# A change to a kernel

A Trainium2 kernel in raw Bass. Each change is traced through the code before it is run; then its result is given, and at the end why.

## The inputs

From the reference program:

~~~python
kernel_name = 'mk_decoder_preln_d2_seqx_r4_13de55'
~~~

The reference program's inputs, by name, type and shape:

~~~text
x: float32 [2, 512, 256]
ctx_1024: float32 [2, 1024, 256]
L0_attn_Wq: float32 [256, 256]
L0_attn_bq: float32 [256]
L0_attn_Wk: float32 [256, 256]
L0_attn_bk: float32 [256]
L0_attn_Wv: float32 [256, 256]
L0_attn_bv: float32 [256]
L0_attn_Wo: float32 [256, 256]
L0_attn_bo: float32 [256]
L0_xattn_Wq: float32 [256, 256]
L0_xattn_bq: float32 [256]
L0_xattn_Wk: float32 [256, 256]
L0_xattn_bk: float32 [256]
L0_xattn_Wv: float32 [256, 256]
L0_xattn_bv: float32 [256]
L0_xattn_Wo: float32 [256, 256]
L0_xattn_bo: float32 [256]
L0_ffn_gate_w: float32 [256, 8]
L0_ffn_w_gate: float32 [8, 256, 512]
L0_ffn_w_up: float32 [8, 256, 512]
L0_ffn_w_down: float32 [8, 512, 256]
L0_ffn_ws_gate: float32 [256, 512]
L0_ffn_ws_up: float32 [256, 512]
L0_ffn_ws_down: float32 [512, 256]
L1_attn_Wqkv: float32 [256, 768]
L1_attn_Wout: float32 [256, 256]
L1_xattn_Wq: float32 [256, 512]
L1_xattn_Wk: float32 [256, 512]
L1_xattn_Wv: float32 [256, 512]
L1_xattn_Wo: float32 [512, 256]
L1_xattn_bo: float32 [256]
L1_ffn_W1: float32 [8, 256, 1024]
L1_ffn_b1: float32 [8, 1024]
L1_ffn_W2: float32 [8, 1024, 256]
L1_ffn_b2: float32 [8, 256]
~~~

## The kernel

This version passes the check below. Parts that the changes do not touch are left out, as marked.

~~~python
import numpy as np
from contextlib import ExitStack, contextmanager
import concourse.bass as bass
from concourse import mybir
FP32 = mybir.dt.float32
BF16 = mybir.dt.bfloat16
FP32R = mybir.dt.float32r
I32 = mybir.dt.int32
U32 = mybir.dt.uint32
ALU = mybir.AluOpType
ACT = mybir.ActivationFunctionType
AX = mybir.AxisListType
P = 128
B, S, E = 2, 512, 256
CTX = 1024
N = B * S
NT = N // P
ST = S // P
CT = CTX // P
KE = E // P
H, D = 16, 16
G = H // 4
VW = 32
# ... lines 24 to 26 left out
ROWS = D * len(Q_ROWS)
MAX_ROWS = 2
H1, D1 = 8, 64
# ... lines 30 to 32 left out
TABLE_SET = "natural_log_exp_and_others"
class Scope:
    def __init__(self, nc, ctx, tag):
        self.nc, self.ctx, self.tag, self.sems = nc, ctx, tag, []
    def sb(self, name, shape, dt=FP32):
        return self.ctx.enter_context(self.nc.sbuf_tensor(f"{self.tag}_{name}", shape, dt))
    def ps(self, name, shape=(P, 512), dt=FP32):
        return self.ctx.enter_context(self.nc.psum_tensor(f"{self.tag}_{name}", list(shape), dt))
    def sem(self, name):
        s = self.ctx.enter_context(self.nc.semaphore(f"{self.tag}_{name}"))
        self.sems.append(s)
        return s
@contextmanager
def stage(nc, tag):
    with ExitStack() as ctx:
        s = Scope(nc, ctx, tag)
        yield s
        for sem in s.sems:
            nc.gpsimd.sem_clear(sem)
        nc.all_engine_barrier()
class Pair:
    def __init__(self, hi, lo):
        self.hi, self.lo = hi, lo
    def __getitem__(self, key):
        return Pair(self.hi[key], self.lo[key])
    def rearrange(self, *a, **k):
        return Pair(self.hi.rearrange(*a, **k), self.lo.rearrange(*a, **k))
def matmul3(nc, out, a, b, start, stop):
    nc.tensor.matmul(out, a.hi, b.hi, start=start, stop=False)
    nc.tensor.matmul(out, a.hi, b.lo, start=False, stop=False)
    return nc.tensor.matmul(out, a.lo, b.hi, start=False, stop=stop)
def chain_of(engine, sem):
    n = [0]
    def link(ins):
        n[0] += 1
        ins.then_inc(sem, 1)
        engine.wait_ge(sem, n[0])
# ... lines 70 to 77 left out
        made, high_done = s.sem("made"), s.sem("high_done")
        with nc.Block() as block:
            @block.sync
            def _(sp):
                sp.dma_start(R.x[:, :, :], A["x"].rearrange("b (t p) e -> p (b t) e", p=P)).then_inc(x_in, 16)
                for b in range(B):
                    sp.dma_start(ctx_tok[:, b * CT:(b + 1) * CT, :],
                                 A["ctx_1024"][b].rearrange("(t p) e -> p t e", p=P)).then_inc(ctx_in[b], 16)
                sp.dma_start(R.rope[:, :, :, :], A["rope"].rearrange("c (t p) d -> p c t d", p=P)).then_inc(w_in, 16)
                sp.wait_ge(w_in, 16)
                sp.wait_ge(x_in, 16)
# ... lines 89 to 112 left out
            def _(pe):
                pe.wait_ge(ident_ready, 1)
                for n, (b, k, q) in enumerate(banks):
                    pe.wait_ge(ctx_in[b], 16)
                    if n >= 4:
                        pe.wait_ge(evacuated, n - 3)
                    for i in range(4):
                        last = nc.tensor.transpose(tp[n % 4][:, i * P:(i + 1) * P],
                                                   ctx_tok[:, b * CT + 4 * q + i, k * P:(k + 1) * P], R.ident[:, :])
                    last.then_inc(transposed, 1)
            @block.vector
            def _(dve):
                for n, (b, k, q) in enumerate(banks):
                    dve.wait_ge(high_done, n + 1)
                    part = R.ctxT[:, k, b * CTX + q * 512:b * CTX + (q + 1) * 512]
                    nc.vector.tensor_tensor(part.lo, tp[n % 4][:, :], part.hi.bitcast(FP32), ALU.subtract)\
                        .then_inc(evacuated, 1)
            @block.scalar
            def _(act):
                nc.scalar.preload_act_table_set(TABLE_SET)
                for n, (b, k, q) in enumerate(banks):
                    act.wait_ge(transposed, n + 1)
                    nc.scalar.activation(R.ctxT[:, k, b * CTX + q * 512:b * CTX + (q + 1) * 512].hi,
                                         tp[n % 4][:, :], ACT.Copy).then_inc(high_done, 1)
def stage_norm(nc, R, tag, loads=(), padded=None, splits=()):
# ... lines 138 to 142 left out
        step, var_ready, rs_step, rs_ready = s.sem("step"), s.sem("var"), s.sem("rs_step"), s.sem("rs")
        normed, transposed, high_done, evac = s.sem("normed"), s.sem("transposed"), s.sem("high_done"), s.sem("evac")
# ... lines 145 to 149 left out
            def _(pool):
                if padded is not None:
                    nc.gpsimd.memset(padded[:, :, :], 0.0).then_inc(zeroed, 1)
            @block.sync
            def _(sp):
                if padded is not None:
                    sp.wait_ge(zeroed, 1)
                for dst, src in loads:
                    sp.dma_start(dst, src, allow_slow_non_contiguous=True).then_inc(weights_in, 16)
                if loads:
                    sp.wait_ge(weights_in, 16 * len(loads))
# ... lines 161 to 204 left out
            def _(pe):
                for n, (k, q) in enumerate(banks):
                    for i in range(4):
                        pe.wait_ge(normed, 4 * q + i + 1)
                        last = nc.tensor.transpose(tp[n][:, i * P:(i + 1) * P],
                                                   R.xn[:, 4 * q + i, k * P:(k + 1) * P], R.ident[:, :])
                    last.then_inc(transposed, 1)
def stage_project(nc, R, tag, m, kind, wq, wk, wv, bq=None, bk=None, bv=None):
    cross = kind == "cross"
    src, kt_n = (R.ctxT, CT) if cross else (R.xnT, ST)
    keys = kt_n * P
    chunks = [(b, w, k, c) for b in range(B) for w, n in (("q", 1), ("k", keys // 512))
              for c in range(n) for k in range(KE)]
# ... lines 218 to 223 left out
        feat = [s.ps(f"feat{i}") for i in range(4)]
        vps = [s.ps(f"v{i}") for i in range(2)]
        tok = [s.ps(f"tok{i}") for i in range(2)]
        if n_tok:
            qk = s.sb("qk", [P, n_tok, E])
# ... lines 229 to 232 left out
        v_mm, v_evac = s.sem("v_mm"), s.sem("v_evac")
        feat_ready, high_ready, rest_ready, rest_used = (s.sem(n) for n in ("feat", "high", "rest", "rest_used"))
        dve_step, middle_ready, stored, ones, reduced = (s.sem(n) for n in (
            "dve_step", "middle_ready", "stored", "ones", "reduced"))
# ... lines 237 to 386 left out
def stage_attend(nc, R, tag, m, kind):
# ... lines 388 to 390 left out
    GR = B * G
    QPG = 1 if window else kt_n // 2
    UPG = 4 * QPG
    units = GR * UPG
    cols = 7 * P if window else 1024
    rows = ROWS if yat else ROWS + MAX_ROWS
    PR = 8
    NS, NA = (3, 2) if yat else (2, 1)
    AHEAD = 2 if window else 1
    MU = 8 if window else 32
    LAG = 6 if yat else 4
# ... lines 402 to 404 left out
    with stage(nc, f"{tag}a") as s:
        qst = s.sb("qst", [ROWS + MAX_ROWS, H, S], BF16)
        kst = s.sb("kst", [ROWS + MAX_ROWS, H, keys], BF16)
        probs = s.sb("probs", [P, PR, 1024])
        lnb = s.sb("lnb", [P, 3, 1024]) if yat else None
        den, rec, accs = (s.sb(n, [P, 2, 512]) for n in ("den", "rec", "accs"))
        sc = [s.ps(f"sc{i}", [P, 1024]) for i in range(NS)]
        acc = [s.ps(f"acc{i}") for i in range(NA)]
        if not yat:
            mxs = [s.ps(f"mxs{i}") for i in range(2)]
            mxt = s.ps("mxt")
            mx = s.sb("mx", [P, 2, ST, 4, 2])
            mxm = s.sb("mxm", [P, 2, ST, 4])
            neg = s.sb("neg", [4, MAX_ROWS, S], BF16)
        stack_in = [s.sem(f"stack_in{g}") for g in range(G)]
        scores_ready, probs_ready, pv_done = s.sem("scores_ready"), s.sem("probs_ready"), s.sem("pv_done")
        ln_done, rec_done, once_done, ones = s.sem("ln_done"), s.sem("rec_done"), s.sem("once_done"), s.sem("ones")
        den_ready, den_ln, den_rec, step, acc_free, acc_in = (s.sem(n) for n in (
            "den_ready", "den_ln", "den_rec", "step", "acc_free", "acc_in"))
        max_mm, max_red, max_done, max_t, neg_step, neg_ready = (s.sem(n) for n in (
            "max_mm", "max_red", "max_done", "max_t", "neg_step", "neg_ready"))
        placed = [s.sem(f"placed{i}") for i in range(2)]
        def after(u):
            g = u // UPG - 1
            return g if g >= 0 and u % UPG == min(6 if yat else 4, UPG - 1) else None
# ... lines 430 to 436 left out
        with nc.Block() as block:
# ... lines 438 to 467 left out
            def _(pool):
                nc.gpsimd.memset(m.vaug[:, :, :, D:VW], 1.0).then_inc(ones, 1)
                if not yat:
                    pool.wait_ge(ones, 1)
                    nc.gpsimd.memset(kst[ROWS:ROWS + MAX_ROWS, :, :], 1.0).then_inc(ones, 1)
            @block.tensor
            def _(pe):
                def stacks(gr):
                    pe.wait_ge(stack_in[gr % G], 16 * loads_per_group * (gr // G + 1))
                def max_unit(mu):
# ... lines 478 to 492 left out
                    else:
                        h, qt, half = 4 * (gr % G) + i // 8, i // 2 % 4, i % 2
# ... lines 495 to 502 left out
                def scores(u):
                    gr, kp = u // UPG, u % UPG // 4
# ... lines 505 to 518 left out
                    else:
                        for i in range(2):
                            kt = 2 * kp + i
# ... lines 522 to 524 left out
                def pv(quad, piece):
                    gr, kp = quad // QPG, quad % QPG
# ... lines 527 to 533 left out
                    if window:
                        for kt in ([piece] if piece == 0 else [piece - 1, piece]):
                            at = base[kt] + (P if kt < piece else 0)
# ... lines 537 to 541 left out
                    else:
                        i, kt = piece // 2, 2 * kp + piece // 2
# ... lines 544 to 567 left out
            def _(act):
                nc.scalar.preload_act_table_set(TABLE_SET)
                def weights(u):
# ... lines 571 to 573 left out
                    nc.scalar.activation(probs[:, u % PR, 0:cols], sc[u % NS][:, 0:cols], ACT.Exp,
                                         scale=float(D) ** -0.5).then_inc(probs_ready, 1)
# ... lines 576 to 583 left out
                def sums(gr):
                    act.wait_ge(den_ready, gr + 1)
                    nc.scalar.activation(rec[:, gr % 2, :], den[:, gr % 2, :], ACT.Ln).then_inc(den_ln, 1)
                    act.wait_ge(den_ln, gr + 1)
                    nc.scalar.activation(rec[:, gr % 2, :], rec[:, gr % 2, :], ACT.Exp, scale=-1.0).then_inc(den_rec, 1)
# ... lines 589 to 597 left out
            def _(dve):
                link = chain_of(dve, step)
                def max_unit(mu):
# ... lines 601 to 603 left out
                    if window:
                        j, half = i // 2, i % 2
                        if half == 0:
                            nc.vector.tensor_reduce(out=out[:, 0, j, 0:1], in_=ps[:, P:2 * P], op=ALU.max, axis=AX.X)
                            ins = nc.vector.tensor_reduce(out=out[:, 1, j, 0:1], in_=ps[:, 2 * P:4 * P], op=ALU.max,
                                                          axis=AX.X)
# ... lines 610 to 617 left out
                def max_halves(gr):
# ... lines 619 to 621 left out
                    else:
                        nc.vector.tensor_tensor(mxm[:, gr % 2], mx[:, gr % 2, :, :, 0], mx[:, gr % 2, :, :, 1], ALU.max)\
                            .then_inc(max_done, 1)
                def max_rows(gr):
                    dve.wait_ge(max_t, gr + 1)
                    if gr >= 1:
                        dve.wait_ge(placed[(gr - 1) % 2], 16 * MAX_ROWS * ((gr - 1) // 2 + 1))
                    high, mid = (neg[:, i, :] for i in range(MAX_ROWS))
                    nc.vector.tensor_scalar(high, mxt[0:4, :], -1.0, None, ALU.mult).then_inc(neg_step, 1)
                    dve.wait_ge(neg_step, gr + 1)
                    nc.vector.scalar_tensor_tensor(out=mid, in0=mxt[0:4, :], scalar=-1.0, in1=high, op0=ALU.mult,
                                                   op1=ALU.subtract).then_inc(neg_ready, 1)
                def weights(u):
                    dve.wait_ge(rec_done, u + 1)
                    nc.vector.scalar_tensor_tensor(out=lnb[:, u % 3, :], in0=sc[u % NS][:, :], scalar=1.0,
                                                   in1=lnb[:, u % 3, :], op0=ALU.add, op1=ALU.mult).then_inc(once_done, 1)
                    dve.wait_ge(once_done, u + 1)
                    if u >= PR:
                        dve.wait_ge(pv_done, (u - PR) // 4 + 1)
                    nc.vector.scalar_tensor_tensor(out=probs[:, u % PR, :], in0=sc[u % NS][:, :], scalar=1.0,
                                                   in1=lnb[:, u % 3, :], op0=ALU.add, op1=ALU.mult).then_inc(probs_ready, 1)
                def sums_before(gr):
                    a, d = accs[:, gr % 2, :], den[:, gr % 2, :]
                    dve.wait_ge(pv_done, (gr + 1) * QPG)
                    nc.vector.tensor_copy(a, acc[gr % NA][:, :]).then_inc(acc_free, 1)
                    dve.wait_ge(acc_free, gr + 1)
                    if yat:
                        link(nc.vector.stream_shuffle(d, a, [D + i % D for i in range(VW)]))
                        nc.vector.tensor_scalar_add(d, d, 1e-6).then_inc(den_ready, 1)
                    else:
                        nc.vector.stream_shuffle(d, a, [D + i % D for i in range(VW)]).then_inc(den_ready, 1)
                def sums_after(gr):
                    a, d, r = accs[:, gr % 2, :], den[:, gr % 2, :], rec[:, gr % 2, :]
                    dve.wait_ge(den_rec, gr + 1)
# ... lines 656 to 693 left out
def stage_out(nc, R, tag, outT, w, bias):
    with stage(nc, f"{tag}o") as s:
        ps = [s.ps(f"y{i}") for i in range(NT)]
        ready, added = s.sem("ready"), s.sem("added")
        with nc.Block() as block:
            @block.tensor
            def _(pe):
                for t in range(NT):
                    b, at = t // ST, t % ST * P
                    for g in range(G):
                        last = nc.tensor.matmul(ps[t][:, 0:E], outT[b][:, g, at:at + P], w[:, g, :],
                                                start=g == 0, stop=bias is None and g == G - 1)
                    if bias is not None:
                        last = nc.tensor.matmul(ps[t][:, 0:E], R.ones_row[:, :], bias[:, :], start=False, stop=True)
                    last.then_inc(ready, 1)
            @block.vector
            def _(dve):
                for t in range(NT):
                    dve.wait_ge(ready, t + 1)
                    nc.vector.tensor_tensor(R.x[:, t, :], R.x[:, t, :], ps[t][:, 0:E], ALU.add).then_inc(added, 1)
def attention16(nc, A, R, tag, kind, wq, wk, wv, wo, bq=None, bk=None, bv=None, bo=None):
    keys = CTX if kind == "cross" else S
    with ExitStack() as ctx:
        m = Resident()
        def sb(name, shape, dt=FP32, ctx=ctx):
            return ctx.enter_context(nc.sbuf_tensor(f"{tag}_{name}", shape, dt))
        m.vaug = sb("vaug", [P, B * keys // P, H, VW])
        m.outT = [R.xn[:, :, :].rearrange("p (g a) e -> p g (a e)", g=G), sb("out1", [P, G, S])[:, :, :]]
        m.q_dram, m.k_dram = ([nc.dram_tensor(f"{tag}_{n}_parts{b}", (PARTS, E, t), BF16, kind="Internal").ap()
                               for b in range(B)] for n, t in (("q", S), ("k", keys)))
        w_out = sb("wo", [P, G, E])
        wo_j = wo.rearrange("(g j d) n -> j d g n", g=G, j=4)
        loads = [(w_out[VW * j:VW * j + D, :, :], wo_j[j]) for j in range(4)]
        b_out = None
        if bo is not None:
            b_out = sb("bo", [1, E])
            loads.append((b_out[:, :], bo.rearrange("(a n) -> a n", a=1)))
        with ExitStack() as projection:
            w = [Pair(*(sb(n + part, [P, KE, E], FP32R, projection) for part in "hl")) for n in ("wq", "wk", "wv")]
            bias = []
            for n, a in (("bq", bq), ("bk", bk)):
                t = None
                if a is not None:
                    t = sb(n, [P, KE] if kind == "cross" else [P, E], FP32, projection)
                    loads.append((t[:, :], a.rearrange("(m p) -> p m", p=P) if kind == "cross" else a.partition_broadcast(P)))
                bias.append(t)
            if bv is not None:
                bias.append(sb("bv", [P, E], FP32, projection))
                loads.append((bias[2][:, :], bv.partition_broadcast(P)))
            with ExitStack() as whole:
                w_full = [sb(n, [P, KE, E], FP32, whole) for n in ("wq", "wk", "wv")]
                splits = [(f[:, :, :], p[:, :, :]) for f, p in zip(w_full, w)]
                loads = [(t[:, :, :], a.rearrange("(k p) n -> p k n", p=P)) for t, a in zip(w_full, (wq, wk, wv))] + loads
                stage_norm(nc, R, f"{tag}n", loads, w_out, splits)
# ... lines 748 to 964 stand in the diff
    e, top, we2 = s.sb("e", [P, NT, NE]), s.sb("top", [P, NT, NE]), s.sb("we2", [P, NT, NE])
    idx, idxf = s.sb("idx", [P, NT, NE], U32), s.sb("idxf", [P, NT, NE])
    col = s.sb("col", [P, NT, 1])
    io_i, io_f = s.sb("io_i", [P, NE], I32), s.sb("io_f", [P, NE])
    ready, shifted, exps, iota_done, step = (s.sem(n) for n in ("r_logits", "r_shifted", "r_exps", "r_iota", "r_step"))
    bc = lambda ap: ap.broadcast_to([P, NT, NE])
    @block.tensor
    def _(pe):
        for t in range(NT):
            for k in range(KE):
                last = matmul3(nc, logits[:, t, :], R.xnT[:, k, t * P:(t + 1) * P], gate_w[:, k, :],
                                        start=k == 0, stop=k == KE - 1)
        last.then_inc(ready, 1)
    @block.gpsimd
    def _(pool):
        nc.gpsimd.iota(io_i[:, :], pattern=[[1, NE]], base=0, channel_multiplier=0).then_inc(iota_done, 1)
    @block.scalar
    def _(act):
        act.wait_ge(shifted, 1)
        nc.scalar.activation(e[:, :, :], e[:, :, :], ACT.Exp).then_inc(exps, 1)
    @block.vector
    def _(dve):
        link = chain_of(dve, step)
        v = nc.vector
        dve.wait_ge(ready, 1)
        link(v.tensor_reduce(out=col[:, :, 0], in_=logits[:, :, :], op=ALU.max, axis=AX.X))
        v.tensor_tensor(e[:, :, :], logits[:, :, :], bc(col[:, :, :]), ALU.subtract).then_inc(shifted, 1)
        dve.wait_ge(exps, 1)
        link(v.tensor_reduce(out=col[:, :, 0], in_=e[:, :, :], op=ALU.add, axis=AX.X))
        link(v.reciprocal(col[:, :, :], col[:, :, :]))
        link(v.tensor_tensor(e[:, :, :], e[:, :, :], bc(col[:, :, :]), ALU.mult))
        for t in range(NT):
            last = v.max(top[:, t, :], e[:, t, :])
        link(last)
        for t in range(NT):
            last = v.max_index(idx[:, t, :], top[:, t, :], e[:, t, :])
        link(last)
        link(v.tensor_copy(idxf[:, :, :], idx[:, :, :]))
        link(v.tensor_tensor(col[:, :, :], top[:, :, 0:1], top[:, :, 1:2], ALU.add))
        link(v.tensor_scalar_add(col[:, :, :], col[:, :, :], 1e-20))
# ... lines 1005 to 1014 left out
def route_hash(nc, R, s, m, block):
# ... lines 1016 to 1019 left out
    iota_done, step = s.sem("h_iota"), s.sem("h_step")
    b1_t, b1_ready, wt_mm, wt_done = (s.sem(n) for n in ("h_b1t", "h_b1", "h_wt_mm", "h_wt"))
    tp = s.ps("b1_tp")
    wps = s.ps("wt_ps", [NE, N])
    routed = s.sem("h_routed")
    @block.gpsimd
    def _(pool):
        nc.gpsimd.iota(io_i[:, :], pattern=[[1, NE]], base=0, channel_multiplier=0).then_inc(iota_done, 1)
    @block.tensor
    def _(pe):
        rows = m.b1_rows.shape[0]
        nc.tensor.transpose(tp[:, 0:rows], m.b1_rows[:, :], R.ident[0:rows, 0:rows]).then_inc(b1_t, 1)
        pe.wait_ge(routed, 1)
        for t in range(NT):
            last = nc.tensor.transpose(wps[:, t * P:(t + 1) * P], m.we[:, t, :], R.ident[:, :])
        last.then_inc(wt_mm, 1)
    @block.vector
    def _(dve):
        link = chain_of(dve, step)
        v = nc.vector
        dve.wait_ge(b1_t, 1)
        v.tensor_copy(m.b1[:, :], tp[:, 0:m.b1_rows.shape[0]]).then_inc(b1_ready, 1)
# ... lines 1042 to 1063 left out
        v.tensor_scalar(m.we[:, :, :], m.we[:, :, :], 0.5, None, ALU.mult).then_inc(routed, 1)
# ... lines 1065 to 1067 left out
def stage_experts(nc, R, m, tag, experts, hid, gated):
    HT = hid // P
    n_w = 3 if gated else 2
    slot_w = n_w * KE * hid
    CH = N // 512
    units = [(e, c) for e in range(len(experts)) for c in range(CH)]
    with stage(nc, tag) as s:
# ... lines 1075 to 1082 left out
        w_in, w_high, w_low, hid_done, h_high = (s.sem(n) for n in ("w_in", "w_high", "w_low", "hid_done", "h_high"))
        first_ready, act_done, h_done, y_ready, y_added = (s.sem(n) for n in (
# ... lines 1085 to 1090 left out
        with nc.Block() as block:
            @block.sync
            def _(sp):
                for e, (*drams, _) in enumerate(experts):
                    if e >= 1:
                        sp.wait_ge(w_low, e)
                    at = 0
# ... lines 1098 to 1227 left out
def experts_top2(nc, A, R):
    with ExitStack() as ctx:
        m = Resident()
        m.we = ctx.enter_context(nc.sbuf_tensor("f_we", [P, NT, 8], FP32))
        full = ctx.enter_context(nc.sbuf_tensor("f_gate_w", [P, KE, 8], FP32))
        gate_w = Pair(*(ctx.enter_context(nc.sbuf_tensor(f"f_gate_{n}", [P, KE, 8], FP32R)) for n in "hl"))
        stage_norm(nc, R, "fn", [(full[:, :, :], A["L0_ffn_gate_w"].rearrange("(k p) n -> p k n", p=P))],
                   splits=[(full[:, :, :], gate_w[:, :, :])])
# ... lines 1236 to 1241 left out
def experts_hash(nc, A, R):
    with ExitStack() as ctx:
        m = Resident()
        def sb(name, shape):
            return ctx.enter_context(nc.sbuf_tensor(f"g_{name}", shape, FP32))
# ... lines 1247 to 1255 left out
class Resident:
    pass
def build(nc, A, out, upto=None):
    with ExitStack() as ctx:
        def sb(name, shape, dt=FP32):
            return ctx.enter_context(nc.sbuf_tensor(name, shape, dt))
        R = Resident()
        R.x = sb("x", [P, NT, E])
        R.xn = sb("xn", [P, NT, E])
        R.xnT = Pair(sb("xnT_h", [P, KE, N], FP32R), sb("xnT_l", [P, KE, N], FP32R))
        R.ident = sb("ident", [P, P])
        R.ident_b = sb("ident_b", [P, P], BF16)
        R.window = sb("window", [P, 2, 2 * P], BF16)
        R.ones_row = sb("ones_row", [1, P])
        R.yat_one = sb("yat_one", [P, 1])
        R.rope = sb("rope_t", [P, 2, ST, D])
        stored = ctx.enter_context(nc.semaphore("out_stored"))
# ... lines 1273 to 1284 left out
            R.ctxT = Pair(*(ctx_tiles.enter_context(nc.sbuf_tensor(f"ctxT_{n}", [P, KE, B * CTX], FP32R)) for n in "hl"))
# ... lines 1286 to 1289 left out
        if upto is None or len(parts) in upto:
# ... lines 1291 to 1294 left out
                def _(sp):
                    sp.dma_start(out.rearrange("b (t p) e -> p (b t) e", p=P), R.x[:, :, :]).then_inc(stored, 16)
                    sp.wait_ge(stored, 16)
# ... lines 1298 to 1321 left out
~~~

## The check

Each version is built for the chip and then run in the instruction-level simulator with its race detector on. The run must end, and the outputs must be finite and agree with the reference within bounds. A version can fail by a data race, a semaphore race, a deadlock, NaN or inf, wrong values, a read of memory that it has not written, or a refusal by the build. The simulator fills memory that was never written with NaN and refuses most reads of bytes that still belong to an earlier tile.

## Change 1, to the kernel above

~~~diff
--- before.py
+++ after.py
@@ -748,217 +748,284 @@
             stage_project(nc, R, tag, m, kind, *w, *bias)
         stage_attend(nc, R, tag, m, kind)
         stage_out(nc, R, tag, m.outT, w_out, b_out)
-def stage_project_wide(nc, R, m, b, wq, wk, wv):
-    chunks = [("q", mt, 0) for mt in range(H1 // 2)] + [("k", mt, c) for c in range(CTX // 512) for mt in range(H1 // 2)]
-    with stage(nc, f"cp{b}") as s:
-        feat = [s.ps(f"feat{i}") for i in range(5)]
-        vps = [s.ps(f"v{i}") for i in range(3)]
-        feat_ready, even_done, odd_done, copied, v_mm, v_evac, pads = (s.sem(n) for n in (
-            "feat_ready", "even_done", "odd_done", "copied", "v_mm", "v_evac", "pads"))
+def stage_wide(nc, R, wq, wk, wv, w_out, b_out):
+    HP = H1 // 2
+    PAIRS = B * HP
+    units = PAIRS * CT
+    RP, PR, LAG = 3, 3, 2
+    CQ = CTX // 512
+    def side_tasks(p, i):
+        out = []
+        if i == 3 and p >= 1:
+            out.append(("den", p - 1, 0))
+        if p + 1 < PAIRS:
+            out += [("max", p + 1, k) for k in range(16 * i // 5, 16 * (i + 1) // 5) if i < 5]
+            if i == 6:
+                out.append(("rows", p + 1, 0))
+        if p + 2 < PAIRS:
+            out += {5: [("q", p + 2, 0), ("k", p + 2, 0)], 6: [("k", p + 2, 1)]}.get(i, [])
+        if p // 2 + 1 < PAIRS // 2:
+            out += {6: [("v", p // 2 + 1, 2 * (p % 2))], 7: [("v", p // 2 + 1, 2 * (p % 2) + 1)]}.get(i, [])
+        if p == HP and i >= 6:
+            out += [("out", 0, 2 * (i - 6) + k) for k in range(2)]
+        return out
+    before = [("q", 0, 0), ("k", 0, 0), ("k", 0, 1)] + [("max", 0, i) for i in range(8)]
+    before += [("q", 1, 0), ("k", 1, 0), ("k", 1, 1)] + [("max", 0, i) for i in range(8, 16)]
+    before += [("v", 0, i) for i in range(2)] + [("rows", 0, 0)] + [("v", 0, i) for i in range(2, 4)]
+    behind = [("den", PAIRS - 1, 0)] + [("out", 1, i) for i in range(ST)]
+    order = before + [t for p in range(PAIRS) for i in range(CT) for t in side_tasks(p, i)] + behind
+    number = {t: n for n, t in enumerate(order)}
+    with stage(nc, "c") as s:
+        q1, q2 = (s.sb(n, [P, 2 * RP, S], FP32R) for n in ("q1", "q2"))
+        k1, k2 = (s.sb(n, [P, 2 * RP, CTX], FP32R) for n in ("k1", "k2"))
+        v = s.sb("v", [P, 2, CT, 4 * D1])
+        probs = s.sb("probs", [P, PR, 1024])
+        total = s.sb("total", [P, 2, 1024])
+        rec, den = ([total[:, i, c * 512:(c + 1) * 512] for i in range(2)] for c in range(2))
+        acc_s = s.sb("acc_s", [P, 512])
+        ones = s.sb("ones", [P, D1])
+        mx, mxm = s.sb("mx", [P, 2, 2, ST, CQ]), s.sb("mxm", [P, 2, 2, ST])
+        outT = R.xn[:, :, :].rearrange("p (g a) e -> p g (a e)", g=G)
+        sc = [s.ps(f"sc{i}", [P, 1024]) for i in range(2)]
+        side_ps = [s.ps(f"side{i}") for i in range(2)]
+        acc, sums = s.ps("acc"), s.ps("sums")
+        side_mm, side_done, high_done = s.sem("side_mm"), s.sem("side_done"), s.sem("high_done")
+        scores_ready, probs_ready, pv_done, summed = (s.sem(n) for n in ("scores_ready", "probs_ready", "pv_done", "summed"))
+        acc_copied, den_ln, den_rec, divided = (s.sem(n) for n in ("acc_copied", "den_ln", "den_rec", "divided"))
+        pads, max_done, step = s.sem("pads"), s.sem("max_done"), s.sem("step")
+        def halves(j):
+            return (slice(0, D1), slice(D1, P)) if j == 0 else (slice(D1, P), slice(0, D1))
+        def sums_with(u):
+            return (CT - 1) * (u // CT) + max(u % CT, 1)
         with nc.Block() as block:
+            @block.gpsimd
+            def _(pool):
+                nc.gpsimd.memset(ones[:, :], 1.0).then_inc(pads, 1)
+                for slot in range(2 * RP):
+                    other = halves(slot % 2)[1]
+                    nc.gpsimd.memset(q2[other, slot, :], 0.0).then_inc(pads, 1)
+                    nc.gpsimd.memset(k2[other, slot, :], 1.0).then_inc(pads, 1)
+                for u in range(units):
+                    p, kt = u // CT, u % CT
+                    if kt == 0:
+                        continue
+                    pool.wait_ge(probs_ready, u + 1)
+                    if kt == 1 and p >= 2:
+                        pool.wait_ge(divided, p - 1)
+                    out = total[:, p % 2, :]
+                    if kt >= 2:
+                        pool.wait_ge(summed, sums_with(u) - 1)
+                    nc.gpsimd.tensor_tensor(out, probs[:, (u - 1) % PR, :] if kt == 1 else out, probs[:, u % PR, :],
+                                            ALU.add).then_inc(summed, 1)
             @block.tensor
             def _(pe):
-                for n, (which, mt, c) in enumerate(chunks):
-                    if n >= 5:
-                        pe.wait_ge(even_done, n - 4)
-                        pe.wait_ge(odd_done, n - 4)
-                    w, x, at = (wq, R.xnT, b * S) if which == "q" else (wk, R.ctxT, b * CTX + c * 512)
-                    for k in range(KE):
-                        last = matmul3(nc, feat[n % 5][:, :], w[:, k, mt * P:(mt + 1) * P], x[:, k, at:at + 512],
-                                                start=k == 0, stop=k == KE - 1)
-                    last.then_inc(feat_ready, 1)
-                for kt in range(CT):
-                    if kt >= 3:
-                        pe.wait_ge(v_evac, kt - 2)
-                    for k in range(KE):
-                        last = matmul3(nc, vps[kt % 3][:, :], R.ctxT[:, k, b * CTX + kt * P:b * CTX + (kt + 1) * P],
-                                                wv[:, k, :], start=k == 0, stop=k == KE - 1)
-                    last.then_inc(v_mm, 1)
-            def target(which, wide):
-                return {("q", 1): m.q, ("k", 1): m.k, ("q", 0): m.qb, ("k", 0): m.kb}[(which, wide)]
+                def side(n):
+                    kind, p, i = order[n]
+                    ps = side_ps[n % 2]
+                    if n >= 2:
+                        pe.wait_ge(side_done, n - 1)
+                    b, g = p // HP, p % HP
+                    if kind in "qk":
+                        w, x, at = (wq, R.xnT, b * S) if kind == "q" else (wk, R.ctxT, b * CTX + i * 512)
+                        for k in range(KE):
+                            last = matmul3(nc, ps[:, :], w[:, k, g * P:(g + 1) * P], x[:, k, at:at + 512],
+                                           start=k == 0, stop=k == KE - 1)
+                    if kind == "v":
+                        for j in range(2):
+                            at = (p // 2) * CTX + (2 * i + j) * P
+                            for k in range(KE):
+                                last = matmul3(nc, ps[:, j * 256:(j + 1) * 256], R.ctxT[:, k, at:at + P],
+                                               wv[:, k, p % 2 * 256:(p % 2 + 1) * 256], start=k == 0, stop=k == KE - 1)
+                    if kind == "max":
+                        slot, qt, c = p % RP * 2 + i // 8, i // 2 % 4, i % 2
+                        pe.wait_ge(side_done, number["k", p, 1] + 1)
+                        last = nc.tensor.matmul(ps[:, :], q1[:, slot, qt * P:(qt + 1) * P],
+                                                k1[:, slot, c * 512:(c + 1) * 512], start=True, stop=True)
+                    if kind == "rows":
+                        pe.wait_ge(max_done, p + 1)
+                        for j in range(2):
+                            row = D1 * (1 - j)
+                            for t in range(ST):
+                                last = nc.tensor.matmul(ps[row:row + 1, t * P:(t + 1) * P], mxm[:, p % 2, j, t:t + 1],
+                                                        R.ident[:, :], start=True, stop=True)
+                    if kind == "den":
+                        pe.wait_ge(summed, (CT - 1) * (p + 1))
+                        pe.wait_ge(pads, 1)
+                        for j in range(2):
+                            last = nc.tensor.matmul(ps[D1 * j:D1 * (j + 1), :], ones[:, :],
+                                                    total[:, p % 2, j * 512:(j + 1) * 512], start=True, stop=True)
+                    if kind == "out":
+                        pe.wait_ge(divided, HP * (p + 1))
+                        for g in range(G):
+                            nc.tensor.matmul(ps[:, 0:E], outT[:, g, i * P:(i + 1) * P], w_out[:, g, :],
+                                             start=g == 0, stop=False)
+                        last = nc.tensor.matmul(ps[:, 0:E], R.ones_row[:, :], b_out[:, :], start=False, stop=True)
+                    last.then_inc(side_mm, 1)
+                def scores(u):
+                    p, kt = u // CT, u % CT
+                    if kt == 0:
+                        pe.wait_ge(side_done, number["rows", p, 0] + 1)
+                        pe.wait_ge(pads, 1 + 4 * RP)
+                    if u >= 2:
+                        pe.wait_ge(probs_ready, u - 1)
+                    for j in range(2):
+                        slot, out = p % RP * 2 + j, sc[u % 2][:, j * 512:(j + 1) * 512]
+                        nc.tensor.matmul(out, k1[:, slot, kt * P:(kt + 1) * P], q1[:, slot, :], start=True, stop=False)
+                        last = nc.tensor.matmul(out, k2[:, slot, kt * P:(kt + 1) * P], q2[:, slot, :],
+                                                start=False, stop=True)
+                    last.then_inc(scores_ready, 1)
+                def pv(u):
+                    p, kt = u // CT, u % CT
+                    pe.wait_ge(probs_ready, u + 1)
+                    if kt == 0:
+                        if p >= 1:
+                            pe.wait_ge(acc_copied, p)
+                        pe.wait_ge(side_done, number["v", p // 2, 3] + 1)
+                    for j in range(2):
+                        at = (2 * (p % 2) + j) * D1
+                        last = nc.tensor.matmul(acc[D1 * j:D1 * (j + 1), :], v[:, p // 2 % 2, kt, at:at + D1],
+                                                probs[:, u % PR, j * 512:(j + 1) * 512], start=kt == 0, stop=kt == CT - 1)
+                    last.then_inc(pv_done, 1)
+                n = 0
+                for n in range(len(before)):
+                    side(n)
+                n = len(before)
+                for u in range(units + LAG):
+                    if u < units:
+                        scores(u)
+                        for _ in side_tasks(u // CT, u % CT):
+                            side(n)
+                            n += 1
+                    if u >= LAG:
+                        pv(u - LAG)
+                for n in range(n, len(order)):
+                    side(n)
             @block.scalar
             def _(act):
                 nc.scalar.preload_act_table_set(TABLE_SET)
-                act.wait_ge(pads, 2)
-                for n, (which, mt, c) in enumerate(chunks):
-                    act.wait_ge(feat_ready, n + 1)
-                    nc.scalar.activation(target(which, 1)[0:D1, 2 * mt, c * 512:(c + 1) * 512],
-                                         feat[n % 5][0:D1, :], ACT.Copy).then_inc(even_done, 1)
-            @block.vector
-            def _(dve):
-                dve.wait_ge(pads, 2)
-                for n, (which, mt, c) in enumerate(chunks):
-                    dve.wait_ge(feat_ready, n + 1)
-                    nc.vector.tensor_copy(target(which, 1)[0:D1, 2 * mt + 1, c * 512:(c + 1) * 512],
-                                          feat[n % 5][D1:P, :]).then_inc(odd_done, 1)
-                for kt in range(CT):
-                    dve.wait_ge(v_mm, kt + 1)
-                    ps = vps[kt % 3][:, :].rearrange("p (h o d) -> p h o d", o=2, d=D1)
-                    out = m.vaug[:, kt, :, :].rearrange("p (h o) (u d) -> p h o u d", o=2, u=2)
-                    nc.vector.tensor_copy(out[:, :, 0, 0, :], ps[:, :, 0, :])
-                    nc.vector.tensor_copy(out[:, :, 1, 1, :], ps[:, :, 1, :]).then_inc(v_evac, 1)
-            @block.gpsimd
-            def _(pool):
-                if b == 0:
-                    nc.gpsimd.memset(m.q[D1:P, :, :], 0.0).then_inc(pads, 1)
-                    nc.gpsimd.memset(m.k[D1:P, :, :], 0.0).then_inc(copied, 1)
-                    pool.wait_ge(copied, 1)
-                    nc.gpsimd.memset(m.k[D1:D1 + 1, :, :], 1.0).then_inc(pads, 1)
-                    pool.wait_ge(pads, 2)
-                    v = m.vaug[:, :, :, :].rearrange("p t (h o) (u d) -> p (t h) o u d", o=2, u=2)
-                    nc.gpsimd.memset(v[:, :, 0, 1, :], 1.0).then_inc(pads, 1)
-                    nc.gpsimd.memset(v[:, :, 1, 0, :], 1.0).then_inc(pads, 1)
-                    pool.wait_ge(pads, 4)
-                else:
-                    nc.gpsimd.nop().then_inc(pads, 2)
-                for n, (which, mt, c) in enumerate(chunks):
-                    pool.wait_ge(even_done, n + 1)
-                    pool.wait_ge(odd_done, n + 1)
-                    nc.gpsimd.tensor_copy(target(which, 0)[:, 2 * mt:2 * mt + 2, c * 512:(c + 1) * 512],
-                                          target(which, 1)[0:D1, 2 * mt:2 * mt + 2, c * 512:(c + 1) * 512])
-def stage_max_wide(nc, R, m, b):
-    with stage(nc, f"cm{b}") as s:
-        mx = s.sb("mx", [P, ST, H1])
-        neg = s.sb("neg", [H1, S])
-        sc = [s.ps(f"sc{i}", [P, 1024]) for i in range(3)]
-        mxt = s.ps("mxt")
-        ready, reduced, transposed, negated, placed = (s.sem(n) for n in (
-            "ready", "reduced", "transposed", "negated", "placed"))
-        units = [(h, qt) for h in range(H1) for qt in range(ST)]
-        with nc.Block() as block:
-            @block.tensor
-            def _(pe):
-                for n, (h, qt) in enumerate(units):
-                    if n >= 3:
-                        pe.wait_ge(reduced, n - 2)
-                    for c in range(2):
-                        last = nc.tensor.matmul(sc[n % 3][:, c * 512:(c + 1) * 512], m.qb[:, h, qt * P:(qt + 1) * P],
-                                                m.kb[:, h, c * 512:(c + 1) * 512], start=True, stop=True)
-                    last.then_inc(ready, 1)
-                pe.wait_ge(reduced, len(units))
-                for t in range(ST):
-                    last = nc.tensor.transpose(mxt[0:H1, t * P:(t + 1) * P], mx[:, t, :], R.ident[:, :])
-                last.then_inc(transposed, 1)
-            @block.vector
-            def _(dve):
-                for n, (h, qt) in enumerate(units):
-                    dve.wait_ge(ready, n + 1)
-                    nc.vector.tensor_reduce(out=mx[:, qt, h:h + 1], in_=sc[n % 3][:, :], op=ALU.max, axis=AX.X)\
-                        .then_inc(reduced, 1)
-                dve.wait_ge(transposed, 1)
-                nc.vector.tensor_scalar(neg[:, :], mxt[0:H1, :], -1.0, None, ALU.mult).then_inc(negated, 1)
-            @block.sync
-            def _(sp):
-                sp.wait_ge(negated, 1)
-                sp.dma_start(m.q[D1:D1 + 1, :, :], neg[:, :]).then_inc(placed, 16)
-                sp.wait_ge(placed, 16)
-def stage_attend_wide(nc, R, m, b):
-    KP = CT // 2
-    units = H1 * KP
-    PR = 4
-    with stage(nc, f"ca{b}") as s:
-        probs = m.scratch[:, 0:PR * 1024].rearrange("p (u n) -> p u n", u=PR)
-        den, rec = (m.scratch[:, (PR + i) * 1024:(PR + i + 1) * 1024].rearrange("p (g n) -> p g n", g=2) for i in range(2))
-        tmp = s.sb("tmp", [P, 2, 512])
-        sc = [s.ps(f"sc{i}", [P, 1024]) for i in range(2)]
-        acc = [s.ps(f"acc{i}") for i in range(4)]
-        scores_ready, probs_ready, pv_done = s.sem("scores_ready"), s.sem("probs_ready"), s.sem("pv_done")
-        den_ready, den_ln, den_rec, step, acc_free = (s.sem(n) for n in ("den_ready", "den_ln", "den_rec", "step", "acc_free"))
-        with nc.Block() as block:
-            @block.tensor
-            def _(pe):
-                def scores(u):
-                    h, kp = u // KP, u % KP
-                    if u >= 2:
-                        pe.wait_ge(probs_ready, u - 1)
-                    for i in range(2):
-                        kt = 2 * kp + i
-                        last = nc.tensor.matmul(sc[u % 2][:, i * 512:(i + 1) * 512], m.k[:, h, kt * P:(kt + 1) * P],
-                                                m.q[:, h, :], start=True, stop=True)
-                    last.then_inc(scores_ready, 1)
-                def pv(u):
-                    h, kp = u // KP, u % KP
-                    pe.wait_ge(probs_ready, u + 1)
-                    if h >= 4 and kp == 0:
-                        pe.wait_ge(acc_free, h // 2 - 1)
-                    for i in range(2):
-                        kt = 2 * kp + i
-                        last = nc.tensor.matmul(acc[h % 4][:, :], m.vaug[:, kt, h, :],
-                                                probs[:, u % PR, i * 512:(i + 1) * 512], start=kt == 0, stop=kt == CT - 1)
-                    last.then_inc(pv_done, 1)
-                for u in range(units + 1):
-                    if u < units:
-                        scores(u)
-                    if u >= 1:
-                        pv(u - 1)
-            def after(u):
-                g = (u - 3) // (2 * KP) - 1
-                return g if g >= 0 and (u - 3) % (2 * KP) == 0 else None
-            @block.scalar
-            def _(act):
-                nc.scalar.preload_act_table_set(TABLE_SET)
-                def sums(g):
-                    act.wait_ge(den_ready, g + 1)
-                    nc.scalar.activation(rec[:, g % 2, :], den[:, g % 2, :], ACT.Ln).then_inc(den_ln, 1)
-                    act.wait_ge(den_ln, g + 1)
-                    nc.scalar.activation(rec[:, g % 2, :], rec[:, g % 2, :], ACT.Exp, scale=-1.0).then_inc(den_rec, 1)
+                highs = [0]
+                def side(n):
+                    kind, p, i = order[n]
+                    if kind == "den":
+                        act.wait_ge(side_done, n + 1)
+                        nc.scalar.activation(rec[p % 2], den[p % 2], ACT.Ln).then_inc(den_ln, 1)
+                        act.wait_ge(den_ln, p + 1)
+                        nc.scalar.activation(rec[p % 2], rec[p % 2], ACT.Exp, scale=-1.0).then_inc(den_rec, 1)
+                    if kind in "qk":
+                        act.wait_ge(side_mm, n + 1)
+                        if p >= RP:
+                            act.wait_ge(scores_ready, CT * (p - RP + 1))
+                        for j in range(2):
+                            own, other = halves(j)
+                            src, slot = side_ps[n % 2][own, :], p % RP * 2 + j
+                            if kind == "q":
+                                nc.scalar.activation(q1[own, slot, :], src, ACT.Copy)
+                                last = nc.scalar.activation(q1[other, slot, :], src, ACT.Copy)
+                            else:
+                                nc.scalar.activation(k1[own, slot, i * 512:(i + 1) * 512], src, ACT.Copy)
+                                last = nc.scalar.activation(k2[own, slot, i * 512:(i + 1) * 512], src, ACT.Copy)
+                        last.then_inc(high_done, 1)
+                for n in range(len(before)):
+                    side(n)
+                n = len(before)
                 for u in range(units):
                     act.wait_ge(scores_ready, u + 1)
                     if u >= PR:
                         act.wait_ge(pv_done, u - PR + 1)
+                        act.wait_ge(summed, sums_with(u - PR))
                     nc.scalar.activation(probs[:, u % PR, :], sc[u % 2][:, :], ACT.Exp, scale=float(D1) ** -0.5)\
                         .then_inc(probs_ready, 1)
-                    if after(u) is not None:
-                        sums(after(u))
-                sums(H1 // 2 - 1)
+                    for _ in side_tasks(u // CT, u % CT):
+                        side(n)
+                        n += 1
+                for n in range(n, len(order)):
+                    side(n)
             @block.vector
             def _(dve):
                 link = chain_of(dve, step)
-                for g in range(H1 // 2):
-                    even, odd = acc[2 * (g % 2)], acc[2 * (g % 2) + 1]
-                    d, r, t = den[:, g % 2, :], rec[:, g % 2, :], tmp[:, g % 2, :]
-                    dve.wait_ge(pv_done, 2 * KP * (g + 1))
-                    nc.vector.tensor_copy(den[0:D1, g % 2, :], even[D1:P, :])
-                    nc.vector.tensor_copy(den[D1:P, g % 2, :], odd[0:D1, :]).then_inc(den_ready, 1)
-                    dve.wait_ge(den_rec, g + 1)
-                    link(nc.vector.tensor_tensor(t, d, r, ALU.mult))
-                    link(nc.vector.scalar_tensor_tensor(out=t, in0=t, scalar=-2.0, in1=r, op0=ALU.add, op1=ALU.mult))
-                    nc.vector.scalar_tensor_tensor(out=m.outT[b][0:D1, g, :], in0=even[0:D1, :], scalar=-1.0,
-                                                   in1=tmp[0:D1, g % 2, :], op0=ALU.mult, op1=ALU.mult)
-                    nc.vector.scalar_tensor_tensor(out=m.outT[b][D1:P, g, :], in0=odd[D1:P, :], scalar=-1.0,
-                                                   in1=tmp[D1:P, g % 2, :], op0=ALU.mult, op1=ALU.mult)\
-                        .then_inc(acc_free, 1)
+                highs = [0]
+                def side(n):
+                    kind, p, i = order[n]
+                    ps = side_ps[n % 2]
+                    dve.wait_ge(side_mm, n + 1)
+                    if kind in "qk":
+                        highs[0] += 1
+                        dve.wait_ge(high_done, highs[0])
+                        for j in range(2):
+                            own, other = halves(j)
+                            slot, at = p % RP * 2 + j, slice(i * 512, (i + 1) * 512)
+                            if kind == "q":
+                                high, low = q1[own, slot, :], q2[own, slot, :]
+                            else:
+                                high, low = k1[own, slot, at], k1[other, slot, at]
+                            last = nc.vector.tensor_tensor(low, ps[own, :], high.bitcast(FP32), ALU.subtract)
+                    if kind == "v":
+                        if p >= 2:
+                            dve.wait_ge(pv_done, 2 * CT * (p - 1))
+                        last = nc.vector.tensor_copy(v[:, p % 2, 2 * i:2 * i + 2, :],
+                                                     ps[:, :].rearrange("p (t n) -> p t n", t=2))
+                    if kind == "max":
+                        last = nc.vector.tensor_reduce(out=mx[:, p % 2, i // 8, i // 2 % 4, i % 2:i % 2 + 1], in_=ps[:, :],
+                                                       op=ALU.max, axis=AX.X)
+                    if kind == "rows":
+                        dve.wait_ge(pads, 1 + 4 * RP)
+                        for j in range(2):
+                            row = D1 * (1 - j)
+                            last = nc.vector.tensor_scalar(q2[row:row + 1, p % RP * 2 + j, :], ps[row:row + 1, :], -1.0,
+                                                           None, ALU.mult)
+                    if kind == "den":
+                        last = nc.vector.tensor_copy(den[p % 2], ps[:, :])
+                    if kind == "out":
+                        x = R.x[:, p * ST + i, :]
+                        last = nc.vector.tensor_tensor(x, x, ps[:, 0:E], ALU.add)
+                    last.then_inc(side_done, 1)
+                    if kind == "max" and i == 15:
+                        dve.wait_ge(side_done, n + 1)
+                        nc.vector.tensor_tensor(mxm[:, p % 2], mx[:, p % 2, :, :, 0], mx[:, p % 2, :, :, 1], ALU.max)\
+                            .then_inc(max_done, 1)
+                def copy_acc(p):
+                    dve.wait_ge(pv_done, CT * (p + 1))
+                    if p >= 1:
+                        dve.wait_ge(divided, p)
+                    nc.vector.tensor_copy(acc_s[:, :], acc[:, :]).then_inc(acc_copied, 1)
+                def divide(p):
+                    dve.wait_ge(den_rec, p + 1)
+                    dve.wait_ge(acc_copied, p + 1)
+                    d, r = den[p % 2], rec[p % 2]
+                    link(nc.vector.tensor_tensor(d, d, r, ALU.mult))
+                    link(nc.vector.scalar_tensor_tensor(out=d, in0=d, scalar=-2.0, in1=r, op0=ALU.add, op1=ALU.mult))
+                    nc.vector.scalar_tensor_tensor(out=outT[:, p % HP, :], in0=acc_s[:, :], scalar=-1.0, in1=d,
+                                                   op0=ALU.mult, op1=ALU.mult).then_inc(divided, 1)
+                for n in range(len(before)):
+                    side(n)
+                n = len(before)
+                for u in range(units):
+                    p, i = u // CT, u % CT
+                    if i == LAG and p >= 1:
+                        copy_acc(p - 1)
+                    for _ in side_tasks(p, i):
+                        side(n)
+                        n += 1
+                    if i == 4 and p >= 1:
+                        divide(p - 1)
+                copy_acc(PAIRS - 1)
+                side(n)
+                divide(PAIRS - 1)
+                for n in range(n + 1, len(order)):
+                    side(n)
 def attention_wide(nc, A, R):
     with ExitStack() as ctx:
-        m = Resident()
-        def sb(name, shape, dt=FP32):
+        def sb(name, shape, dt=FP32, ctx=ctx):
             return ctx.enter_context(nc.sbuf_tensor(f"c_{name}", shape, dt))
-        m.q, m.k = sb("q", [P, H1, S]), sb("k", [P, H1, CTX])
-        m.scratch = sb("scratch", [P, H1 * (S + CTX) // 2])
-        half_q = H1 * S // 2
-        m.qb = m.scratch[0:D1, 0:half_q].bitcast(BF16).rearrange("p (h t) -> p h t", h=H1)
-        m.kb = m.scratch[0:D1, half_q:].bitcast(BF16).rearrange("p (h t) -> p h t", h=H1)
-        m.vaug = sb("vaug", [P, CT, H1, 2 * D1])
-        m.outT = [R.xn[:, :, :].rearrange("p (g a) e -> p g (a e)", g=G)]
         w_out, b_out = sb("wo", [P, G, E]), sb("bo", [1, E])
-        projection = ctx.enter_context(ExitStack())
-        w = [Pair(*(projection.enter_context(nc.sbuf_tensor(f"c_{n}{part}", [P, KE, H1 * D1], FP32R)) for part in "hl"))
-             for n in ("wq", "wk", "wv")]
-        flat = m.k[:, :, :].rearrange("p h t -> p (h t)")
-        n_w = KE * H1 * D1
-        w_full = [flat[:, i * n_w:(i + 1) * n_w].rearrange("p (k n) -> p k n", k=KE) for i in range(3)]
-        loads = [(t[:, :, :], A[f"L1_xattn_{n}"].rearrange("(k p) n -> p k n", p=P))
-                 for t, n in zip(w_full + [w_out], ("Wq", "Wk", "Wv", "Wo"))]
-        loads.append((b_out[:, :], A["L1_xattn_bo"].rearrange("(a n) -> a n", a=1)))
-        stage_norm(nc, R, "cn", loads, splits=[(f[:, :, :], p[:, :, :]) for f, p in zip(w_full, w)])
-        for b in range(B):
-            stage_project_wide(nc, R, m, b, *w)
-            if b == B - 1:
-                projection.close()
-                m.outT.append(sb("out1", [P, G, S])[:, :, :])
-            stage_max_wide(nc, R, m, b)
-            stage_attend_wide(nc, R, m, b)
-        stage_out(nc, R, "c", m.outT, w_out, b_out)
+        w = [Pair(*(sb(n + part, [P, KE, H1 * D1], FP32R) for part in "hl")) for n in ("wq", "wk", "wv")]
+        with ExitStack() as whole:
+            w_full = [sb(n, [P, KE, H1 * D1], FP32, whole) for n in ("wq", "wk", "wv")]
+            loads = [(t[:, :, :], A[f"L1_xattn_{n}"].rearrange("(k p) n -> p k n", p=P))
+                     for t, n in zip(w_full + [w_out], ("Wq", "Wk", "Wv", "Wo"))]
+            loads.append((b_out[:, :], A["L1_xattn_bo"].rearrange("(a n) -> a n", a=1)))
+            stage_norm(nc, R, "cn", loads, splits=[(f[:, :, :], p[:, :, :]) for f, p in zip(w_full, w)])
+        stage_wide(nc, R, *w, w_out, b_out)
 def route_top2(nc, R, s, m, gate_w, block):
     NE = 8
     logits = s.ps("logits", [P, NT, NE])
~~~

### Trace

1. The diff, hunk by hunk.
- `stage_project_wide`, `stage_max_wide` and `stage_attend_wide` go, with `m.scratch`, `m.vaug` and the DMA into row D1.
- `stage_wide` arrives: `side_tasks`, `order`, `number`; SBUF q1, q2, k1, k2, v, probs, total, acc_s, ones, mx, mxm; PSUM sc0-1, side0-1, acc, sums.
- Pool: memsets (`pads`) and probability sums (`summed`). PE: side tasks, scores, pv. ACT: high parts, exp, logarithms. DVE: low parts, max, rows, copies, divide, output add.
- `attention_wide`: `w_full` gets its own tensors; one stage follows the norm.

2. PSUM: sc takes 2x2 banks, side 2, acc 1, sums 1, so 8 of 8. SBUF bytes per partition: residents x 8192, xn 8192, xnT 16384, ident 512, ident_b 256, window 1024, ones_row 512, yat_one 4, rope 512, ctxT 32768, giving 68356. wo 4096, bo 1024 and w 24576 bring 98052. Stage: q 24576, k 49152, v 16384, probs 12288, total 8192, acc_s 2048, ones 256, mx 128, mxm 64, giving 113088. Total 211140 against about 208 KiB (224 less 16 KiB, the Trainium skill's SBUF page). It fits by about 1,700 bytes, on the printed allocations; lines 1273-1284 are left out.

3. Algebra of the stacked operands. For j=0, own=0:64. ACT writes q1[own]=q1[other]=q_hi, k1[own]=k2[own]=k_hi. DVE writes q2[own]=q_lo and k1[other]=k_lo. Then k1.T q1 = k_hi q_hi + k_lo q_hi, and k2.T q2 adds k_hi q_lo plus 1.0 times row 64 of q2, which holds -max. For j=1, `row = D1 * (1 - j)` is 0, inside other=0:64. The remaining rows of q2[other] are memset 0. Slot parity equals j, so the pads stay valid. The max product lacks k_hi q_lo, but the same shift enters numerator and denominator.

4. Are all bytes present before the first max? PE waits `number["k", p, 1] + 1` on side_done; DVE's increment follows its `high_done` wait, so both ACT copies and both low parts are in. Pads: 1 + 2*6 = 13 = `1 + 4 * RP`; scores and the row write both wait for 13. The memsets of q2 and k2 touch only the other half, apart from own writes. Closed.

5. Side bank reuse: task n waits side_done n-1, so task n-2 is evacuated. For q/k that includes ACT's read, since DVE waited high_done first; this also keeps ACT and DVE off one bank at once. `kind in "qk"` holds for "q" and "k" only. All three engines walk `order` alike; `highs` counts only q/k on DVE, matching ACT's increments.

6. Ring of RP=3. The q of pair 3 is issued at p=1, i=5 and overwrites slots of pair 0; ACT waits `CT * (p - RP + 1)` = 8 scores_ready, all of pair 0. DVE inherits it through high_done. Pair 7 waits 40. Rows of pair 3 come at p=2, later still.

7. probs ring of 3. exp(3) waits pv_done 1 and `sums_with(0)` = 1, the sum at u=1, which reads probs 0 and 1. exp(11) waits sums_with(8)=8, the first sum of pair 1. At the end, sums_with(60)=7*7+4=53. Correct. Scores(u) wait probs_ready u-1, so exp(u-2) has read the bank.

8. total holds the sums, then rec in 0:512 and den in 512:1024. Does the den copy overwrite unread sums? DVE waits side_mm of the den matmuls, which read both halves. ACT writes rec only after side_done. Pool reopens the slot at kt==1, p=2 with divided>=1. Pool's in-place sums wait `sums_with(u) - 1`: at u=2 that is 1. Closed. PE's den(p-1) waits 7p; the last is 56 = 8*7.

9. v: group 2 goes into slot 0 and waits pv_done 16, pairs 0 and 1. Group 3 waits 32. Tasks at p even are indices 0,1 and at p odd 2,3; the wide column half is p%2 of the group and the batch p//2. Head offset `(2 * (p % 2) + j) * D1` gives head 2g+j.

10. Matmul placement. acc is written in 0:64 and 64:128 with two open groups in one bank. The Trainium skill's PSUM page clears bits per bank and quadrant, so the halves are independent. It also says float32r matmuls force the full column group; every float32r product here writes 128 partitions, while pv, den and rows are plain fp32. The four row pieces per j each start and stop at once, so cleared bits harm nothing.

11. Deadlock trial at p=1. PE iteration 10: scores(10), max tasks, then pv(8), which waits acc_copied 1. DVE at i=2 copies first, needing pv_done 8, given at iteration 9. Iteration 11: den(0) needs summed 7, whose inputs exist. ACT does exp(11) (pv_done 9 from iteration 10), then Ln and Exp after side_done. DVE divides at i=4 after its sides; PE's iteration 12 sides are served before it. Iteration 13: q waits side_done of the last max but one; ACT serves q after exp(13), needing pv_done 11, pv(10) at iteration 12. Iteration 14: rows wait max_done 3, given after max 15 at i=4. No cycle.

12. End and middle. out(0,·) runs at p=4, i=6,7 with divided>=4; divide(3) is at p=4, i=4, and divide(4), which rewrites outT[:,0], at p=5, i=4, after DVE waited side_mm for all four outs. Tail: PE does pv(62), pv(63), den(7), outs; DVE does copy_acc(7), side(den), divide(7), outs waiting divided 8. `n` at that point is den's index on every engine.

13. DVE chains: the mxm op waits its own side_done n+1; divide waits den_rec and acc_copied, then links both steps; acc_s is rewritten only after divided. Two-SBUF-input ops start both inputs at the same partition. Pool touches SBUF only. A float32r memset on Pool is new; the Trainium skill does not say whether that dtype is refused there, so it remains a builder uncertainty.

14. Weighing. No race, cycle or missing writer was found. The riskiest new access is DVE's den copy over `total`, closed by `dve.wait_ge(side_mm, n + 1)` and Pool's `pool.wait_ge(divided, p - 1)`. Residual risk is a build refusal over the margin of about 1,700 bytes or the float32r memset. The forecast is a pass.

Verdict before the run: it passes the check (chance of passing: 70 in 100).

### Result

The version was refused by the build.

~~~text
AssertionError: memset: ap has dtype dt.float32r, which MEMSET cannot write (the compiler back end fails NEFF generation with NCC_IXCG864, an ISA check); memset a float32 bitcast of the access pattern instead, ap.bitcast(dt.float32), which fills it with the constant's float32 bits (a float32r matmul truncates the low 12 mantissa bits of whatever the tile holds)
  line 1349, in <lambda>: lambda: attention_wide(nc, A, R),
  line 1028, in attention_wide: stage_wide(nc, R, *w, w_out, b_out)
  line 801, in stage_wide: @block.gpsimd
  line 806, in _: nc.gpsimd.memset(q2[other, slot, :], 0.0).then_inc(pads, 1)
~~~

## Trying a fix

Step 13 found this fault as a builder uncertainty: `q2` and `k2` are FP32R tensors, and MEMSET cannot write dt.float32r. Line 806 fills `q2` with 0.0; the next line would meet the same refusal for `k2` with 1.0. Both need FP32 views.

~~~diff
--- before.py
+++ after.py
@@ -804,6 +804,6 @@
                 for slot in range(2 * RP):
                     other = halves(slot % 2)[1]
-                    nc.gpsimd.memset(q2[other, slot, :], 0.0).then_inc(pads, 1)
-                    nc.gpsimd.memset(k2[other, slot, :], 1.0).then_inc(pads, 1)
+                    nc.gpsimd.memset(q2[other, slot, :].bitcast(FP32), 0.0).then_inc(pads, 1)
+                    nc.gpsimd.memset(k2[other, slot, :].bitcast(FP32), 1.0).then_inc(pads, 1)
                 for u in range(units):
                     p, kt = u // CT, u % CT
~~~

The views write the same bytes as FP32, and 0.0 and 1.0 lose nothing when the low 12 mantissa bits are cut. The `pads` count stays 13 and no space is added. The build had already passed the allocations of `stage_wide`, so the space margin held. What remains is a fault hidden behind the refusal, in the one-row matmuls or in an order between engines; the waits retrace without a gap. Chance of passing: 82 in 100.

The patched version failed with a data race.

~~~text
RaceCondition: Serialization hazard (Pool instruction with Q7 core 4 writing SBUF partitions 64-79 then Pool instruction with Q7 core 0 writing SBUF partitions 64-79): the earlier instruction is Pool instruction #86 and engine Pool is only synchronized with Pool instructions through #85 when the current instruction issues; two Q7 cores both reading, or both writing, the same 16 SBUF partitions at the same time can corrupt data and hang the Pool engine (seen on trn2 hardware). Make the Pool engine wait for the earlier instruction's completion before it issues the current one.
Earlier instruction:
I-11050 :  PL Memset out=[dt.float32@c_ones_set:[[64, 128], [1, 64]]] mode=Const constant=1065353216  update:S[c_pads]++1
Current instruction:
I-11051 :  PL Memset out=[dt.float32@c_q2_set+196608:[[3072, 64], [1, 512]]] mode=Const constant=0  update:S[c_pads]++1
~~~

### A second try, on top of the first

The refusal is gone; it hid a second fault. `ones` is filled over 128 partitions, so core 4 writes partitions 64-79. The next Pool instruction is the `q2` memset for slot 0, whose `other` is 64:128. Cores count from the operand's start partition, so core 0 now writes 64-79. Nothing waits between #86 and its successor; the change brought both memsets without a wait. The repair here lets the `ones` memset complete first. One Pool wait on `pads` at 1 serves all twelve: every later memset starts at 0 or 64 and spans 64 partitions, so cores 0 to 3 always serve the same sixteen within each half. The first `tensor_tensor` over 128 partitions follows `probs_ready`, which follows PE's wait for all 13 counts.

~~~diff
--- before.py
+++ after.py
@@ -802,4 +802,5 @@
             def _(pool):
                 nc.gpsimd.memset(ones[:, :], 1.0).then_inc(pads, 1)
+                pool.wait_ge(pads, 1)
                 for slot in range(2 * RP):
                     other = halves(slot % 2)[1]
~~~

The wait puts completion of the full-width memset ahead of every half-width one. It cannot block, since the increment it needs is on the instruction before it, and the total stays 13. The half-width memsets among themselves never give sixteen partitions to two cores, and later Pool sums, which start at partition 0, follow all 13 counts through `probs_ready`. A fault further on, in the one-row matmuls or the interleaved stages, could still have been hidden, though the retrace found none. Chance of passing: 84 in 100.

The patched version passed the check.

The run confirms both fixes together, that the tiles fit, and the Pool sums as written, in the simulator only; the patched version was not run on a chip. The added wait removes the hazard itself: the `ones` memset has completed before the first half-width memset is issued. The wait gives up only the overlap of the `ones` memset with the memsets after it. The first try's "the waits retrace without a gap" was false: no wait separated the `ones` memset from the first `q2` memset.

## Why change 1 failed

The first rule comes from the message: MEMSET cannot write float32r. Before the change, the printed memsets in the replaced stages filled plain FP32 tiles. The constants 0.0 and 1.0 have no low 12 mantissa bits set, so the pads reach the float32r products exactly.

The second rule comes from the race message and the Trainium skill's GPSIMD page: consecutive Pool instructions are not a barrier between Q7 cores, and a core starts its share of the next instruction when its own share is done. Cores are counted from the operand's start partition, so a full-width memset and one that starts at partition 64 give the same partitions to different cores. In `stage_project_wide`, `pool.wait_ge(pads, 2)` stood between the memsets on `D1:P` and the full-width memsets of `m.vaug`. The change dropped that separation and put the full-width memset first.

On a chip. The build refuses this version, so no program exists and nothing reaches a chip.

The trace in hindsight. Step 13 named the first fault, "A float32r memset on Pool is new", and step 14 kept it as residual risk beside a forecast of a pass. The printed code was suggestive: the replaced stages memset plain float32 tensors, and DVE reads the high part as `high.bitcast(FP32)`.

Step 4 closed the pads on their total, 13, and on the halves that they touch. The total is sound for the engines that wait for it. It says nothing of the Q7 cores inside Pool, and that is where the second fault lay. Step 14's "No race, cycle or missing writer was found" was therefore false.

The SBUF sum of 211140 bytes recounts correctly.

To carry over. When a change allocates a tile as float32r, list every instruction that writes it and check the dtype each may write. For a memset, use a float32 bitcast of the access pattern, as the message puts it, with a constant whose low 12 mantissa bits are zero if the value must reach a float32r matmul exactly. Then compare the start partitions of any two Pool compute instructions that no wait separates, neighbours or not: where they have different Q7 cores both reading, or both writing, the same sixteen partitions, the earlier one must be known to be complete before Pool issues the later one, by a wait on its own semaphore or on one that follows from it, or by an explicit drain.
